# Peeling the first trip of the FFN loops on four engines, and thinning the semaphore waits in the FFN and in the router-logit path

A Trainium2 kernel in raw Bass, reviewed for correctness before it was run.

## The reference

~~~python
import numpy as np
import jax
import jax.numpy as jnp
def _softmax(x, axis=-1):
    return jax.nn.softmax(x, axis=axis)
def _gelu(x):
    return jax.nn.gelu(x, approximate=True)
def _silu(x):
    return jax.nn.silu(x)
def _sigmoid(x):
    return jax.nn.sigmoid(x)
def _layernorm(x, axis=-1, eps=1e-05):
    m = jnp.mean(x, axis=axis, keepdims=True)
    v = jnp.var(x, axis=axis, keepdims=True)
    return (x - m) / jnp.sqrt(v + eps)
def _scatter_add(tgt, idx, src, axis=0):
    return tgt.at[idx].add(src)
def _segment_sum(src, seg, n):
    return jax.ops.segment_sum(src, seg, n)
kernel_name = 'mk_adaln_d1_jaxref_r8_a07717'
def setup_inputs(seed: int=0):
    np.random.seed(seed)
    _w = jnp.asarray
    def _L0_attn_setup():
        import jax, jax.numpy as jnp
        import numpy as np
        H = 4
        def rmsnorm(x, scale, eps=1e-08):
            norm = jnp.linalg.norm(x, axis=-1, keepdims=True) / jnp.sqrt(jnp.float32(x.shape[-1]))
            return scale * (x / (norm + eps))
        def wkv_scan(q, k, v, w):
            B, T, _, D = q.shape
            qT = jnp.swapaxes(q, 0, 1)
            kT = jnp.swapaxes(k, 0, 1)
            vT = jnp.swapaxes(v, 0, 1)
            def step(carry, inp):
                A, z = carry
                qt, kt, vt = inp
                A = w[None, :, :, None] * A + kt[..., None] * vt[..., None, :]
                z = w[None] * z + kt
                S = jnp.einsum('bhd,bhde->bhe', qt, A)
                return ((A, z), (S, z))
            A0 = jnp.zeros((B, H, D, D), q.dtype)
            z0 = jnp.zeros((B, H, D), q.dtype)
            _, (S, Z) = jax.lax.scan(step, (A0, z0), (qT, kT, vT))
            return (jnp.swapaxes(S, 0, 1), jnp.swapaxes(Z, 0, 1))
        key = jax.random.key(seed)
        ks = jax.random.split(key, 12)
        B, T, C = (4, 256, 128)
        inv_sqrt_c = 1.0 / np.sqrt(C)
        return {'x': jax.random.normal(ks[0], (B, T, C), jnp.float32), 'time_decay': jax.random.normal(ks[1], (C,), jnp.float32) * 0.5, 'mix_q': jax.random.uniform(ks[2], (1, 1, C), jnp.float32), 'mix_k': jax.random.uniform(ks[3], (1, 1, C), jnp.float32), 'mix_v': jax.random.uniform(ks[4], (1, 1, C), jnp.float32), 'mix_g': jax.random.uniform(ks[5], (1, 1, C), jnp.float32), 'Wq': jax.random.normal(ks[6], (C, C), jnp.float32) * inv_sqrt_c, 'Wk': jax.random.normal(ks[7], (C, C), jnp.float32) * inv_sqrt_c, 'Wv': jax.random.normal(ks[8], (C, C), jnp.float32) * inv_sqrt_c, 'Wg': jax.random.normal(ks[9], (C, C), jnp.float32) * inv_sqrt_c, 'Wo': jax.random.normal(ks[10], (C, C), jnp.float32) * inv_sqrt_c, 'norm_scale': jnp.ones((C,), jnp.float32)}
    _L0_attn_in = _L0_attn_setup()
    def _L0_ffn_setup():
        import jax, jax.numpy as jnp
        import numpy as np
        B, T, C = (2, 128, 128)
        H = 512
        E_R, E_S, K = (8, 2, 2)
        def _rmsnorm(x, g):
            eps = jnp.finfo(x.dtype).eps
            return x * jax.lax.rsqrt(jnp.mean(x * x, axis=-1, keepdims=True) + eps) * g
        def _experts_mlp(x, g, W1, b1, W2, b2):
            xn = _rmsnorm(x, g)
            h = jnp.einsum('btc,ech->bteh', xn, W1) + b1
            h = jax.nn.gelu(h, approximate=False)
            return jnp.einsum('bteh,ehc->btec', h, W2) + b2
        key = jax.random.key(seed)
        ks = jax.random.split(key, 12)
        s = 0.02
        return {'u': jax.random.normal(ks[0], (B, T, C), dtype=jnp.float32), 'g_shared': jnp.ones((C,), jnp.float32), 'W1_s': jax.random.normal(ks[1], (E_S, C, H), jnp.float32) * s, 'b1_s': jax.random.normal(ks[2], (E_S, H), jnp.float32) * s, 'W2_s': jax.random.normal(ks[3], (E_S, H, C), jnp.float32) * s, 'b2_s': jax.random.normal(ks[4], (E_S, C), jnp.float32) * s, 'g_routed': jnp.ones((C,), jnp.float32), 'W1_r': jax.random.normal(ks[5], (E_R, C, H), jnp.float32) * s, 'b1_r': jax.random.normal(ks[6], (E_R, H), jnp.float32) * s, 'W2_r': jax.random.normal(ks[7], (E_R, H, C), jnp.float32) * s, 'b2_r': jax.random.normal(ks[8], (E_R, C), jnp.float32) * s, 'centroids': jax.random.normal(ks[9], (C, E_R), jnp.float32) * s}
    _L0_ffn_in = _L0_ffn_setup()
    _L0_c = _w((lambda *s: np.random.randn(*s).astype(np.float32) * 0.05)(16, 128))
    _L0_wmod = _w((lambda *s: np.random.randn(*s).astype(np.float32) * 0.05)(128, 6 * 128) * 128 ** (-0.5))
    _d = {'L0_attn_x': _L0_attn_in['x'], 'L0_attn_time_decay': _L0_attn_in['time_decay'], 'L0_attn_mix_q': _L0_attn_in['mix_q'], 'L0_attn_mix_k': _L0_attn_in['mix_k'], 'L0_attn_mix_v': _L0_attn_in['mix_v'], 'L0_attn_mix_g': _L0_attn_in['mix_g'], 'L0_attn_Wq': _L0_attn_in['Wq'], 'L0_attn_Wk': _L0_attn_in['Wk'], 'L0_attn_Wv': _L0_attn_in['Wv'], 'L0_attn_Wg': _L0_attn_in['Wg'], 'L0_attn_Wo': _L0_attn_in['Wo'], 'L0_attn_norm_scale': _L0_attn_in['norm_scale'], 'L0_ffn_g_shared': _L0_ffn_in['g_shared'], 'L0_ffn_W1_s': _L0_ffn_in['W1_s'], 'L0_ffn_b1_s': _L0_ffn_in['b1_s'], 'L0_ffn_W2_s': _L0_ffn_in['W2_s'], 'L0_ffn_b2_s': _L0_ffn_in['b2_s'], 'L0_ffn_g_routed': _L0_ffn_in['g_routed'], 'L0_ffn_W1_r': _L0_ffn_in['W1_r'], 'L0_ffn_b1_r': _L0_ffn_in['b1_r'], 'L0_ffn_W2_r': _L0_ffn_in['W2_r'], 'L0_ffn_b2_r': _L0_ffn_in['b2_r'], 'L0_ffn_centroids': _L0_ffn_in['centroids'], 'L0_c': _L0_c, 'L0_wmod': _L0_wmod}
    _x0 = _d['L0_attn_x']
    _d['L0_attn_x'] = jax.random.normal(jax.random.fold_in(jax.random.key(seed), 1), (16, 256, 128), dtype=_x0.dtype)
    del _x0
    return _d
def reference(L0_attn_x, L0_attn_time_decay, L0_attn_mix_q, L0_attn_mix_k, L0_attn_mix_v, L0_attn_mix_g, L0_attn_Wq, L0_attn_Wk, L0_attn_Wv, L0_attn_Wg, L0_attn_Wo, L0_attn_norm_scale, L0_ffn_g_shared, L0_ffn_W1_s, L0_ffn_b1_s, L0_ffn_W2_s, L0_ffn_b2_s, L0_ffn_g_routed, L0_ffn_W1_r, L0_ffn_b1_r, L0_ffn_W2_r, L0_ffn_b2_r, L0_ffn_centroids, L0_c, L0_wmod):
    def _L0_attn_ref(x, time_decay, mix_q, mix_k, mix_v, mix_g, Wq, Wk, Wv, Wg, Wo, norm_scale):
        import jax, jax.numpy as jnp
        import numpy as np
        H = 4
        def rmsnorm(x, scale, eps=1e-08):
            norm = jnp.linalg.norm(x, axis=-1, keepdims=True) / jnp.sqrt(jnp.float32(x.shape[-1]))
            return scale * (x / (norm + eps))
        def wkv_scan(q, k, v, w):
            B, T, _, D = q.shape
            qT = jnp.swapaxes(q, 0, 1)
            kT = jnp.swapaxes(k, 0, 1)
            vT = jnp.swapaxes(v, 0, 1)
            def step(carry, inp):
                A, z = carry
                qt, kt, vt = inp
                A = w[None, :, :, None] * A + kt[..., None] * vt[..., None, :]
                z = w[None] * z + kt
                S = jnp.einsum('bhd,bhde->bhe', qt, A)
                return ((A, z), (S, z))
            A0 = jnp.zeros((B, H, D, D), q.dtype)
            z0 = jnp.zeros((B, H, D), q.dtype)
            _, (S, Z) = jax.lax.scan(step, (A0, z0), (qT, kT, vT))
            return (jnp.swapaxes(S, 0, 1), jnp.swapaxes(Z, 0, 1))
        B, T, C = x.shape
        D = C // H
        xx = jnp.pad(x, ((0, 0), (1, 0), (0, 0)))[:, :-1]
        xq = x * mix_q + xx * (1.0 - mix_q)
        xk = x * mix_k + xx * (1.0 - mix_k)
        xv = x * mix_v + xx * (1.0 - mix_v)
        xg = x * mix_g + xx * (1.0 - mix_g)
        q = xq @ Wq.T
        k = xk @ Wk.T
        v = xv @ Wv.T
        g = jax.nn.sigmoid(xg @ Wg.T)
        q_exp = jnp.exp(rmsnorm(q, norm_scale))
        k_exp = jnp.exp(rmsnorm(k, norm_scale))
        w = jnp.exp(-jnp.exp(time_decay)).reshape(H, D)
        qh = q_exp.reshape(B, T, H, D)
        kh = k_exp.reshape(B, T, H, D)
        vh = v.reshape(B, T, H, D)
        S, Z = wkv_scan(qh, kh, vh, w)
        Z_scalar = jnp.sum(qh * Z, axis=-1, keepdims=True)
        att = (S / Z_scalar).reshape(B, T, C)
        att = g * att
        return att @ Wo.T
    def _L0_ffn_ref(u, g_shared, W1_s, b1_s, W2_s, b2_s, g_routed, W1_r, b1_r, W2_r, b2_r, centroids):
        import jax, jax.numpy as jnp
        import numpy as np
        B, T, C = (2, 128, 128)
        H = 512
        E_R, E_S, K = (8, 2, 2)
        def _rmsnorm(x, g):
            eps = jnp.finfo(x.dtype).eps
            return x * jax.lax.rsqrt(jnp.mean(x * x, axis=-1, keepdims=True) + eps) * g
        def _experts_mlp(x, g, W1, b1, W2, b2):
            xn = _rmsnorm(x, g)
            h = jnp.einsum('btc,ech->bteh', xn, W1) + b1
            h = jax.nn.gelu(h, approximate=False)
            return jnp.einsum('bteh,ehc->btec', h, W2) + b2
        h_s = _experts_mlp(u, g_shared, W1_s, b1_s, W2_s, b2_s).sum(axis=-2)
        scores = jax.nn.sigmoid(u @ centroids)
        gpk, i_topk = jax.lax.top_k(scores, K)
        gk = gpk / scores.sum(axis=-1, keepdims=True)
        routed_all = _experts_mlp(u, g_routed, W1_r, b1_r, W2_r, b2_r)
        routed_topk = jnp.take_along_axis(routed_all, i_topk[..., None], axis=2)
        h_r = (gk[..., None] * routed_topk).sum(axis=-2)
        return u + h_s + h_r
    x = L0_attn_x
    mod = (_silu(L0_c) @ L0_wmod).reshape(L0_c.shape[0], 6, 1, -1)
    sa, ca, ga, sb, cb, gb = (mod[:, 0], mod[:, 1], mod[:, 2], mod[:, 3], mod[:, 4], mod[:, 5])
    ga = (2 * (ga >= 0) - 1) * jnp.maximum(jnp.abs(ga), 0.25)
    gb = (2 * (gb >= 0) - 1) * jnp.maximum(jnp.abs(gb), 0.25)
    h = _layernorm(x, axis=-1) * (1 + ca) + sa
    x = x + ga * _L0_attn_ref(h, L0_attn_time_decay, L0_attn_mix_q, L0_attn_mix_k, L0_attn_mix_v, L0_attn_mix_g, L0_attn_Wq, L0_attn_Wk, L0_attn_Wv, L0_attn_Wg, L0_attn_Wo, L0_attn_norm_scale)
    h = _layernorm(x, axis=-1) * (1 + cb) + sb
    x = x + gb * _L0_ffn_ref(h, L0_ffn_g_shared, L0_ffn_W1_s, L0_ffn_b1_s, L0_ffn_W2_s, L0_ffn_b2_s, L0_ffn_g_routed, L0_ffn_W1_r, L0_ffn_b1_r, L0_ffn_W2_r, L0_ffn_b2_r, L0_ffn_centroids)
    return x
_drawn_inputs = setup_inputs
def setup_inputs(seed=0):
    import zlib
    import numpy as np
    out = dict(_drawn_inputs(seed))
    spreads = {'L0_attn_norm_scale': (1.0, 0.6),
     'L0_ffn_g_shared': (1.0, 0.6),
     'L0_ffn_g_routed': (1.0, 0.6)}
    factors = {'L0_attn_time_decay': 6.922,
     'L0_attn_mix_q': 8.0,
     'L0_attn_mix_k': 6.029,
     'L0_attn_mix_g': 4.112,
     'L0_attn_Wq': 4.719,
     'L0_attn_Wk': 3.794,
     'L0_ffn_W1_s': 2.936,
     'L0_ffn_b1_s': 8.0,
     'L0_ffn_W2_s': 2.85,
     'L0_ffn_b2_s': 8.0,
     'L0_ffn_W1_r': 8.0,
     'L0_ffn_b1_r': 8.0,
     'L0_ffn_W2_r': 8.0,
     'L0_ffn_b2_r': 44.936,
     'L0_ffn_centroids': 8.0}
    for name, (base, spread) in spreads.items():
        noise = np.random.default_rng([zlib.crc32(name.encode()), seed]).standard_normal(out[name].shape)
        drawn = base * np.exp(spread * noise) if base else spread * noise
        out[name] = jnp.asarray(drawn.astype(out[name].dtype))
    for name, factor in factors.items():
        out[name] = (out[name] * factor).astype(out[name].dtype)
    return out
~~~

## The kernel before

This version passed the check below.

Parts that the change does not touch are left out, as marked.

~~~python
import concourse.bass as bass
from concourse import mybir
from contextlib import ExitStack
F32 = mybir.dt.float32
I32 = mybir.dt.int32
U32 = mybir.dt.uint32
ALU = mybir.AluOpType
ACT = mybir.ActivationFunctionType
AX = mybir.AxisListType
P = 128
NB = 16
T = 256
C = 128
NH = 4
D = C // NH
NT = T // P
CH = 32
NCH = T // CH
BL = 8
NBL = T // BL
NE_S, NE_R = 2, 8
NE = NE_S + NE_R
HID = 512
HC = HID // P
FT = 512
NF = NB * T // FT
FS = FT // P
LN_EPS = 1e-5
RMS_EPS = 1e-8
FFN_EPS = 1.1920929e-07
LAG_OFF = [NBL * sum(BL - m for m in range(l)) for l in range(BL + 1)]
LAGS = LAG_OFF[BL]
PZW = LAGS + T
LG = PZW
STAGES = 9
# ... lines 36 to 45 left out
def pipeline(eng, step):
    first = STAGES - 1
    loops = (NB - first) // 4
    def fixed(i):
        step([Batch.at(i - s) if 0 <= i - s < NB else None for s in range(STAGES)])
    for i in range(first):
        fixed(i)
    with eng.Fori(0, loops) as j:
        for i in range(first, first + 4):
            step([Batch.at(i - s, j) for s in range(STAGES)])
    for i in range(first + 4 * loops, NB + STAGES - 1):
        fixed(i)
def adaln_kernel(nc, x, vecs, cT, wqkvg, wo, wmod, w1s, b1, w2s, b2, w1r, w2r, cent, out):
    ctx = ExitStack()
    with ctx:
        def sb(name, shape, dt=F32):
            return ctx.enter_context(nc.sbuf_tensor(name, shape, dt))
        def pb(name, shape):
            return ctx.enter_context(nc.psum_tensor(name, shape, F32))
        def sem(name):
            return ctx.enter_context(nc.semaphore(name))
        modrow_dram = nc.dram_tensor("modrow_dram", (NB, 4 * C), F32, kind="Internal").ap()
        vec = sb("vec", [P, 8])
        MIX = {"q": 1, "k": 2, "v": 3, "g": 4}
# ... lines 70 to 75 left out
        wm = sb("wm", [P, 6 * C])
        W1 = sb("W1", [P, NE, HID])
        W2 = sb("W2", [P, NE, HC, C])
        b1t = sb("b1t", [P, NE * HC])
        b2t = sb("b2t", [P, NE * C])
        centt = sb("centt", [P, NE_R])
        ident = sb("ident", [P, P])
# ... lines 83 to 104 left out
        def pbuf(name, shape, dt=F32):
            return scope.enter_context(nc.sbuf_tensor(name, shape, dt))
# ... lines 107 to 169 left out
        gate = sb("gate", [P, NB * NT, NE_R])
        hid = [sb(f"hid{i}", [P, HC, FT]) for i in range(2)]
        yb = [sb(f"yb{i}", [P, FS, C]) for i in range(2)]
        acc = sb("acc", [P, FS, C])
        grow = sb("grow", [P, 2, C])
        fout = sb("fout", [P, FS, C])
        psA = pb("psA", [P, 512])
        psQK = pb("psQK", [P, 512])
# ... lines 178 to 181 left out
        names = """passed_dve passed_pool passed_pe ld_w1 ld_w2 ld_c0 ld_c1 ld_c2 ld_out
# ... lines 183 to 189 left out
            w_mm x2_done ln2_st ln2_ag ln2_ve ln2_pow ln2_xn um_done u_done squ_done seu_done u_pow iru_done z_done gu_done fin_done
            t3_mm zTs_done zT_done lg_mm lg_done
            sig_done rt_a rt_b rt_c rt_d rt_e rt_f rt_g gate_done
            h_mm gelu_done y_mm yb_done acc_done grow_free gacc_done fout_done""".split()
        S = {n: sem(n) for n in names}
        ld_x = [sem(f"ld_x{i}") for i in range(2)]
        ld_xr = [sem(f"ld_xr{i}") for i in range(2)]
        ld_rows = [sem(f"ld_rows{i}") for i in range(4)]
        ld_g = sem("ld_g")
        st_o = sem("st_o")
        block = ctx.enter_context(nc.Block())
        @block.sync
        def _(sp):
            def load_x(b):
                if reached(b.n - 1):
                    sp.wait_ge(S["ln1_xn"], b.n - 1)
                sp.dma_start(xb[b.par][:], x[bass.ds(b.n, 1)].rearrange("o (t p) c -> p (o t) c", p=P))\
                  .then_inc(ld_x[b.par], 16)
            def load_xr(b):
                if reached(b.n - 1):
                    sp.wait_ge(S["x2_done"], b.n - 1)
                sp.dma_start(xr[b.par][:], x[bass.ds(b.n, 1)].rearrange("o (t p) c -> p (o t) c", p=P))\
                  .then_inc(ld_xr[b.par], 16)
            def load_rows(b):
                if reached(b.n - 3):
                    sp.wait_ge(S["gu_done"], b.n - 3)
                sp.dma_start(rows[b.quad][:].rearrange("p k c -> p (k c)"),
                             modrow_dram[bass.ds(b.n, 1), :].partition_broadcast(P)
                             .rearrange("p o n -> p (o n)")).then_inc(ld_rows[b.quad], 16)
            sp.dma_start(cTt[:], cT).then_inc(S["ld_c0"], 16)
            sp.dma_start(vec[:], vecs).then_inc(S["ld_c0"], 16)
            sp.dma_start(wm[:], wmod).then_inc(S["ld_c0"], 16)
            sp.dma_start(W4[:], wqkvg).then_inc(S["ld_c1"], 16)
            sp.dma_start(WoT[:], wo).then_inc(S["ld_c1"], 16)
            sp.dma_start(centt[:], cent).then_inc(S["ld_c1"], 16)
            sp.wait_ge(S["mod_row_st"], 3)
            sp.dma_start(modrow_dram, mrow[:].rearrange("b k c -> b (k c)")).then_inc(S["ld_out"], 16)
            sp.dma_start(b1t[:], b1).then_inc(S["ld_c2"], 16)
            sp.dma_start(b2t[:], b2.partition_broadcast(P)).then_inc(S["ld_c2"], 16)
            sp.dma_start(W1[:, 0:NE_S, :], w1s.rearrange("e c h -> c e h")).then_inc(S["ld_w1"], 16)
            sp.dma_start(W1[:, NE_S:NE, :], w1r.rearrange("e c h -> c e h")).then_inc(S["ld_w1"], 16)
            sp.dma_start(W2[:, 0:NE_S], w2s.rearrange("e (k p) c -> p e k c", p=P)).then_inc(S["ld_w2"], 16)
            sp.dma_start(W2[:, NE_S:NE], w2r.rearrange("e (k p) c -> p e k c", p=P)).then_inc(S["ld_w2"], 16)
            sp.wait_ge(S["ld_out"], 16)
            def step(st):
                if st[0] is not None:
                    load_x(st[0])
                if st[5] is not None:
                    load_xr(st[5])
                if st[4] is not None:
                    load_rows(st[4])
            pipeline(sp, step)
            sp.wait_ge(S["lg_done"], NB)
            with sp.Fori(0, NF) as f:
                sp.wait_ge(S["gacc_done"], f)
                sp.dma_start(grow[:], modrow_dram[bass.ds(2 * f, 2), 3 * C:4 * C].partition_broadcast(P)
                             ).then_inc(ld_g, 16)
                sp.wait_ge(S["fout_done"], f + 1)
                sp.dma_start(out[bass.ds(2 * f, 2)].rearrange("b (t p) c -> p (b t) c", p=P), fout[:])\
                  .then_inc(st_o, 16)
            sp.wait_ge(st_o, 16 * NF)
        @block.gpsimd
        def _(pool):
            pool.memset(ident[:], 0.0).then_inc(S["iota_done"], 1)
            pool.memset(blkones[:], 0.0).then_inc(S["iota_done"], 1)
            pool.memset(halfc[:], 0.5).then_inc(S["iota_done"], 1)
            pool.memset(nhalfc[:], -0.5).then_inc(S["iota_done"], 1)
            pool.iota(iota33[:], [[1, CH + 1]], base=0, channel_multiplier=0,
                      allow_small_or_imprecise_dtypes=True).then_inc(S["iota_done"], 1)
            pool.iota(iota_r[:], [[-1, CH]], base=CH - 1, channel_multiplier=0,
                      allow_small_or_imprecise_dtypes=True).then_inc(S["iota_done"], 1)
            pool.iota(iota8[:], [[1, NE_R]], base=0, channel_multiplier=0,
                      allow_small_or_imprecise_dtypes=True).then_inc(S["iota_done"], 1)
            pool.iota(it_s, [[0, T]], base=0, channel_multiplier=1).then_inc(S["iota_done"], 1)
            pool.iota(it_t, [[1, T]], base=0, channel_multiplier=0).then_inc(S["iota_done"], 1)
            pool.wait_ge(S["iota_done"], 9)
            pool.affine_select(out=ident[:], in_=ident[:], compare_op=ALU.not_equal, fill=1.0, base=0,
                               pattern=[[-1, P]], channel_multiplier=1).then_inc(S["iota_done"], 1)
            def powers(b):
                pool.wait_ge(S["ln1_ve"], b.n + 1)
                if reached(b.n - 1):
                    pool.wait_ge(S["ln1_xn"], b.n - 1)
                pool.tensor_tensor(rs1[b.par][:], ve1[b.par][:], nhalfc[:, 0:NT], ALU.pow).then_inc(S["ln1_pow"], 1)
            def mix(b):
                p = b.par
                pool.wait_ge(S["hT_done"], b.n + 1)
                if reached(b.n - 1):
                    pool.wait_ge(S["mix_qk"], 2 * (b.n - 1))
                    pool.wait_ge(S["mix_vg"], 2 * (b.n - 1))
                pool.tensor_tensor(dT[p][:], hT[p][:, 1:T + 1], hT[p][:, 0:T], ALU.subtract).then_inc(S["d_done"], 1)
                pool.wait_ge(S["d_done"], b.n + 1)
                pool.sem_inc(S["passed_pool"], 1)
                for n, c in enumerate("vg"):
                    pool.tensor_scalar(tv[p][:, n, :], dT[p][:], vec[:, MIX[c]:MIX[c] + 1], None, ALU.mult)\
                        .then_inc(S["tv_done"], 1)
                pool.wait_ge(S["tv_done"], 2 * b.n + 2)
                if reached(b.n - 1):
                    pool.wait_ge(S["proj_mm"], b.n - 1)
                for n, c in enumerate("vg"):
                    pool.tensor_tensor(xm[c][p][:], tv[p][:, n, :], hT[p][:, 0:T], ALU.add)\
                        .then_inc(S["mix_vg"], 1)
            def norms(b):
                pool.wait_ge(S["sq_done"], 4 * b.n + 4)
                if reached(b.n - 1):
                    pool.wait_ge(S["nre_done"], b.n - 1)
                pool.tensor_tensor(nrm[b.par][:], ssq[b.par][:], halfc[:], ALU.pow).then_inc(S["nrm_pow"], 1)
            def operands(b):
# ... lines 297 to 300 left out
                for name, c, side, table in (("q16", 16, 1, pw[:, 1:17]), ("k16", 16, 0, pwr[:, 16:32]),
                                             ("q8", 8, 1, pw[:, 1:9]), ("k8", 8, 0, pwr[:, 24:32])):
                    src = qk[p][:, 0:T] if side else qk[p][:, T:2 * T]
                    half = slice(c, 2 * c) if side else slice(0, c)
                    pool.tensor_tensor(
                        lo[name][p][:].rearrange("p (n s) -> p n s", s=2 * c)[:, :, half],
# ... lines 307 to 373 left out
        def _(act):
# ... lines 375 to 407 left out
            def scale_qk(b):
                p = b.par
                act.wait_ge(S["rqk_done"], b.n + 1)
                if reached(b.n - 1):
                    act.wait_ge(S["t2_mm"], b.n - 1)
                for n in range(4):
                    act.activation(qn[p][:, n, :], psQK[:, n * C:(n + 1) * C], ACT.Copy, scale=rqk[p][:, n:n + 1])\
                       .then_inc(S["qn_done"], 1)
            def exp_qk(b):
                p = b.par
                act.wait_ge(S["t2_mm"], b.n + 1)
                if reached(b.n - 1):
                    act.wait_ge(S["lvl_q"], 4 * (b.n - 1))
                    act.wait_ge(S["qz_done"], b.n - 1)
                    act.wait_ge(S["lag_done"], BL * (b.n - 1))
                    act.wait_ge(S["q32_done"], b.n - 1)
                    act.wait_ge(S["k32_done"], b.n - 1)
                act.activation(qk[p][:], psT[:], ACT.Exp, scale=vec[:, 5:6]).then_inc(S["qk_exp"], 1)
            def copy_chunks(b):
                p = b.par
                act.wait_ge(S["u_mm"], b.n + 1)
                if reached(b.n - 1):
                    act.wait_ge(S["scan_done"], b.n - 1)
                act.activation(ue[p][:].rearrange("p e j -> p j e"),
                               psA[:, 0:D * (NCH - 1)].rearrange("p (j e) -> p j e", e=D), ACT.Copy)\
                   .then_inc(S["u_cp"], 1)
                act.wait_ge(S["lvl_mm"], b.n + 1)
                if reached(b.n - 1):
                    act.wait_ge(S["s_mm"], b.n - 1)
                act.activation(sc[p][:], psL[:, 0:T], ACT.Copy).then_inc(S["sc16"], 1)
            def square_u(b):
                p = b.par
                act.wait_ge(S["u_done"], b.n + 1)
                if reached(b.n - 1):
                    act.wait_ge(S["seu_done"], b.n - 1)
                for t in range(NT):
                    if t or reached(b.n):
                        act.wait_ge(S["squ_done"], NT * b.n + t)
                    act.activation(squ[:], uu[p][:, t, :], ACT.Square, scale=float(C) ** -0.5,
                                   accum_out=ssu[p][:, t:t + 1]).then_inc(S["squ_done"], 1)
            def evac_z(b):
                p = b.par
                act.wait_ge(S["t3_mm"], b.n + 1)
                if reached(b.n - 1):
                    act.wait_ge(S["lg_mm"], b.n - 1)
                act.activation(zTs[p][:], psA[:, 0:T], ACT.Copy).then_inc(S["zTs_done"], 1)
                act.activation(zT[:, bass.ds(b.n * T, T)], psA[:, 0:T], ACT.Copy).then_inc(S["zT_done"], 1)
            def step(st):
                for s, work in ((1, evac_h), (7, evac_z), (2, evac_vg), (2, after_proj), (6, square_u),
                                (3, exp_qk), (2, scale_qk), (4, copy_chunks)):
                    if st[s] is not None:
                        work(st[s])
            act.wait_ge(S["ld_c1"], 48)
            act.wait_ge(S["mod_done"], 2)
            act.wait_ge(S["zero_done"], 10)
            pipeline(act, step)
            act.wait_ge(S["lg_done"], NB)
            act.activation(score[:].rearrange("p t e -> p (t e)"), lgt[:], ACT.Sigmoid).then_inc(S["sig_done"], 1)
            act.wait_ge(S["ld_c2"], 32)
            with act.Fori(0, NF) as f:
                for e in range(NE):
                    k = NE * f + e
                    for c in range(HC):
                        act.wait_ge(S["h_mm"], HC * k + c + 1)
                        act.wait_ge(S["y_mm"], k - 1 if e >= 2 else NE * f)
                        psH = psB[:, c * 512:(c + 1) * 512] if c < 3 else psL[:]
                        act.activation(hid[e % 2][:, c, :], psH, ACT.Gelu, bias=b1t[:, e * HC + c:e * HC + c + 1])\
                           .then_inc(S["gelu_done"], 1)
        @block.vector
        def _(dve):
            for p in range(2):
                dve.memset(hT[p][:, 0:1], 0.0).then_inc(S["zero_done"], 1)
                for n in lo:
                    dve.memset(lo[n][p][:], 0.0).then_inc(S["zero_done"], 1)
            dve.wait_ge(S["silu_exp"], 1)
            dve.tensor_scalar_add(silu_r[:], silu_e[:], 1.0).then_inc(S["silu_one"], 1)
            dve.wait_ge(S["silu_one"], 1)
            dve.reciprocal(silu_e[:], silu_r[:]).then_inc(S["silu_rec"], 1)
            dve.wait_ge(S["silu_rec"], 1)
            dve.tensor_tensor(siluT[:], silu_e[:], cTt[:], ALU.mult).then_inc(S["silu_done"], 1)
            dve.wait_ge(S["expd_done"], 1)
            dve.tensor_scalar(nexpd[:], expd[:], 1e30, -1.0, ALU.min, ALU.mult).then_inc(S["nexpd_done"], 1)
            dve.wait_ge(S["iota_done"], 9)
            for h in range(NH):
                dve.memset(blkones[h * D:(h + 1) * D, h * D:(h + 1) * D], 1.0).then_inc(S["consts_v"], 1)
            dve.tensor_tensor(it_x, it_s, it_t, ALU.bitwise_xor).then_inc(S["mask_a"], 1)
            dve.wait_ge(S["mask_a"], 1)
            dve.tensor_scalar(it_m, it_x, 24, 8, ALU.bitwise_and, ALU.bitwise_xor).then_inc(S["mask_b"], 1)
            dve.tensor_scalar(it_y, it_t, 8, 8, ALU.bitwise_and, ALU.bitwise_xor).then_inc(S["mask_b"], 1)
            dve.wait_ge(S["mask_b"], 2)
            dve.tensor_tensor(it_x, it_m, it_y, ALU.bitwise_or).then_inc(S["mask_c"], 1)
            dve.wait_ge(S["mask_c"], 1)
            dve.tensor_scalar(mask8[:], it_x, 0, None, ALU.is_equal).then_inc(S["mask_d"], 1)
            dve.wait_ge(S["pw_done"], 2)
            dve.tensor_copy(wrow[:], pw[:, 1:2].broadcast_to([P, T])).then_inc(S["tabs_done"], 1)
            dve.memset(w32[:, :, 0:1], 0.0).then_inc(S["consts_v"], 1)
            dve.tensor_copy(w32[:, :, 1:NCH - 1], pw[:, CH:CH + 1].unsqueeze(2).broadcast_to([P, D, NCH - 2]))\
                .then_inc(S["tabs_done"], 1)
            dve.wait_ge(S["mod_mm"], 3)
            dve.tensor_copy(modT[:, 0, :], psA[:, 0:NB]).then_inc(S["mod_done"], 1)
            dve.tensor_scalar_add(modT[:, 1, :], psA[:, NB:2 * NB], 1.0).then_inc(S["mod_done"], 1)
            mg = psQK[0:NB, :].rearrange("b (k c) -> b k c", c=C)
            dve.tensor_copy(mrow[:, 1, :], mg[:, 1, :]).then_inc(S["mod_row_st"], 1)
            dve.tensor_scalar_add(mrow[:, 2, :], mg[:, 2, :], 1.0).then_inc(S["mod_row_st"], 1)
            dve.tensor_scalar(msgn[:], mg[:, 0:4:3, :], 0.0, 2.0, ALU.is_ge, ALU.mult).then_inc(S["mod_row_a"], 1)
            dve.tensor_scalar(mneg[:], mg[:, 0:4:3, :], -1.0, 0.25, ALU.mult, ALU.max).then_inc(S["mod_row_a"], 1)
            dve.wait_ge(S["mod_row_a"], 2)
            dve.tensor_tensor(mabs[:], mg[:, 0:4:3, :], mneg[:], ALU.max).then_inc(S["mod_row_b"], 1)
            dve.wait_ge(S["mod_row_b"], 1)
            dve.scalar_tensor_tensor(mrow[:, 0:4:3, :], msgn[:], 1.0, mabs[:], ALU.subtract, ALU.mult)\
                .then_inc(S["mod_row_st"], 1)
            dve.wait_ge(S["ld_w1"], 32)
            dve.tensor_scalar(W1[:, 0:NE_S, :], W1[:, 0:NE_S, :], vec[:, 6:7], None, ALU.mult)\
                .then_inc(S["w1g_done"], 1)
            dve.tensor_scalar(W1[:, NE_S:NE, :], W1[:, NE_S:NE, :], vec[:, 7:8], None, ALU.mult)\
                .then_inc(S["w1g_done"], 1)
            dve.wait_ge(S["consts_v"], NH + 1)
# ... lines 525 to 571 left out
            def operands(b):
# ... lines 573 to 596 left out
                for l in range(BL):
                    dst = pz[p][:, LAG_OFF[l]:LAG_OFF[l + 1]].rearrange("p (n s) -> p n s", s=BL - l)
                    if l == 0:
                        ins = dve.tensor_tensor(dst, q3, k3, ALU.mult)
                    else:
                        ins = dve.scalar_tensor_tensor(dst, k3[:, :, 0:BL - l], pw[:, l:l + 1], q3[:, :, l:BL],
                                                       ALU.mult, ALU.mult)
# ... lines 604 to 672 left out
            def finish_u(b):
# ... lines 674 to 678 left out
                if reached(b.n - 1):
                    dve.wait_ge(S["lg_done"], b.n - 1)
                dve.reciprocal(iru[b.quad][:], ru[p][:]).then_inc(S["iru_done"], 1)
                if reached(b.n - 1):
# ... lines 683 to 686 left out
            def logits(b):
                dve.wait_ge(S["lg_mm"], b.n + 1)
                dve.wait_ge(S["iru_done"], b.n + 1)
                for t in range(NT):
                    ins = dve.tensor_scalar(lgt[:, bass.ds(b.n * (NT * NE_R) + t * NE_R, NE_R)],
                                            psB[:, LG + t * NE_R:LG + (t + 1) * NE_R], iru[b.quad][:, t:t + 1], None,
                                            ALU.mult)
                ins.then_inc(S["lg_done"], 1)
            def step(st):
                for s, work in ((5, sum_up), (6, residual), (0, ln1_stats), (1, mix_qk), (6, ln2_apply),
                                (0, ln1_apply), (8, logits), (2, turn_v), (6, mean_square), (2, qk_norm),
                                (6, finish_u), (3, operands), (4, chunk_states), (4, lag_sums)):
                    if st[s] is not None:
                        work(st[s])
            pipeline(dve, step)
            NTT = NB * NT
            dve.wait_ge(S["sig_done"], 1)
            dve.tensor_reduce(ssc[:], score[:], AX.X, ALU.add).then_inc(S["rt_a"], 1)
            for t in range(NTT):
                dve.max(top[:, t, :], score[:, t, :]).then_inc(S["rt_b"], 1)
            dve.wait_ge(S["rt_a"], 1)
            dve.reciprocal(rsc[:], ssc[:]).then_inc(S["rt_c"], 1)
            dve.wait_ge(S["rt_b"], NTT)
            for t in range(NTT):
                dve.max_index(topi[:, t, :], top[:, t, :], score[:, t, :]).then_inc(S["rt_d"], 1)
            dve.wait_ge(S["rt_c"], 1)
            dve.wait_ge(S["rt_d"], NTT)
            dve.tensor_copy(topf[:], topi[:, :, 0:2]).then_inc(S["rt_e"], 1)
            dve.tensor_tensor(gk[:], top[:, :, 0:2], rsc[:].unsqueeze(2).broadcast_to([P, NTT, 2]), ALU.mult)\
                .then_inc(S["rt_e"], 1)
            dve.wait_ge(S["rt_e"], 2)
            for n in range(2):
                dve.tensor_tensor(hot[:, n], iota8[:].unsqueeze(1).broadcast_to([P, NTT, NE_R]),
                                  topf[:, :, n:n + 1].broadcast_to([P, NTT, NE_R]), ALU.is_equal)\
                    .then_inc(S["rt_f"], 1)
            dve.wait_ge(S["rt_f"], 2)
            for n in range(2):
                dve.tensor_tensor(hot[:, n], hot[:, n], gk[:, :, n:n + 1].broadcast_to([P, NTT, NE_R]), ALU.mult)\
                    .then_inc(S["rt_g"], 1)
            dve.wait_ge(S["rt_g"], 2)
            dve.tensor_tensor(gate[:], hot[:, 0], hot[:, 1], ALU.add).then_inc(S["gate_done"], 1)
            dve.wait_ge(S["gate_done"], 1)
            dve.wait_ge(S["ld_c2"], 32)
            gate_f = gate[:].rearrange("p t e -> p (t e)")
            with dve.Fori(0, NF) as f:
                for e in range(NE):
                    k = NE * f + e
                    psY = (psA, psQK)[e % 2]
                    dve.wait_ge(S["y_mm"], k + 1)
                    dve.wait_ge(S["acc_done"], FS * (k - 1) if e >= 2 else FS * NE * f)
                    dve.tensor_tensor(yb[e % 2][:], psY[:].rearrange("p (t c) -> p t c", c=C),
                                      b2t[:, e * C:(e + 1) * C].unsqueeze(1).broadcast_to([P, FS, C]), ALU.add)\
                        .then_inc(S["yb_done"], 1)
                    dve.wait_ge(S["yb_done"], k + 1)
                    if e:
                        dve.wait_ge(S["acc_done"], FS * k)
                    else:
                        dve.wait_ge(S["fout_done"], f)
                    for t in range(FS):
                        if e == 0:
                            ins = dve.tensor_copy(acc[:, t, :], yb[0][:, t, :])
                        elif e < NE_S:
                            ins = dve.tensor_tensor(acc[:, t, :], acc[:, t, :], yb[e % 2][:, t, :], ALU.add)
                        else:
                            g = gate_f[:, bass.ds(f * (FS * NE_R) + (t * NE_R + e - NE_S), 1)]
                            ins = dve.scalar_tensor_tensor(acc[:, t, :], yb[e % 2][:, t, :], g, acc[:, t, :],
                                                           ALU.mult, ALU.add)
                        ins.then_inc(S["acc_done"], 1)
                dve.wait_ge(ld_g, 16 * (f + 1))
                dve.wait_ge(S["acc_done"], FS * NE * (f + 1))
                dve.tensor_tensor(acc[:].rearrange("p (b t) c -> p b t c", t=NT),
                                  acc[:].rearrange("p (b t) c -> p b t c", t=NT),
                                  grow[:].unsqueeze(2).broadcast_to([P, 2, NT, C]), ALU.mult)\
                    .then_inc(S["gacc_done"], 1)
                dve.wait_ge(S["gacc_done"], f + 1)
                dve.wait_ge(st_o, 16 * f)
                dve.tensor_tensor(fout[:].rearrange("p t c -> p (t c)"), acc[:].rearrange("p t c -> p (t c)"),
                                  Fin[:, bass.ds(f * (FS * C), FS * C)], ALU.add).then_inc(S["fout_done"], 1)
        @block.tensor
        def _(pe):
            def mm(dst, lhsT, rhs, start=True, stop=True):
                return pe.matmul(dst, lhsT, rhs, start=start, stop=stop)
            pe.wait_ge(S["ld_c0"], 48)
            pe.wait_ge(S["silu_done"], 1)
            mm(psA[:, 0:NB], wm[:, 0:C], siluT[:]).then_inc(S["mod_mm"], 1)
            mm(psA[:, NB:2 * NB], wm[:, C:2 * C], siluT[:]).then_inc(S["mod_mm"], 1)
            mm(psQK[0:NB, :], siluT[:], wm[:, 2 * C:6 * C]).then_inc(S["mod_mm"], 1)
            pe.wait_ge(S["iota_done"], 10)
            pe.wait_ge(S["ld_c1"], 48)
            pe.wait_ge(S["consts_v"], NH + 1)
            pe.wait_ge(S["mod_done"], 2)
            pe.wait_ge(S["mod_row_st"], 3)
            def turn_x(b):
                pe.wait_ge(S["ln1_xn"], b.n + 1)
                if reached(b.n):
                    pe.wait_ge(S["hT_done"], b.n)
                if reached(b.n - 3):
                    pe.wait_ge(S["u_cp"], b.n - 3)
                for t in range(NT):
                    ins = pe.transpose(psA[:, t * P:(t + 1) * P], xn[b.par][:, t, :], ident[:])
                ins.then_inc(S["t1_mm"], 1)
            def project(b):
                p = b.par
                pe.wait_ge(S["mix_qk"], 2 * b.n + 2)
                pe.wait_ge(S["mix_vg"], 2 * b.n + 2)
                if reached(b.n):
                    pe.wait_ge(S["qn_done"], 4 * b.n)
                    pe.wait_ge(S["vc_done"], b.n)
                    pe.wait_ge(S["eg_done"], b.n)
                if reached(b.n - 2):
                    pe.wait_ge(S["ssum_done"], b.n - 2)
                for n, c in enumerate("qk"):
                    for t in range(NT):
                        o = (2 * n + t) * C
                        mm(psQK[:, o:o + C], xm[c][p][:, t * P:(t + 1) * P], W4[:, n, :])
                mm(psV[:, 0:T], W4[:, 2, :], xm["v"][p][:])
                mm(psV[:, T:2 * T], W4[:, 3, :], xm["g"][p][:]).then_inc(S["proj_mm"], 1)
            def turn_qk(b):
                pe.wait_ge(S["qn_done"], 4 * b.n + 4)
                if reached(b.n - 2):
                    pe.wait_ge(S["x2_done"], b.n - 2)
                if reached(b.n):
# ... lines 809 to 812 left out
            def scores(b):
# ... lines 814 to 839 left out
                if reached(b.n - 3):
                    pe.wait_ge(S["lg_done"], b.n - 3)
                pe.wait_ge(S["lag_done"], BL * b.n + BL)
                pe.wait_ge(S["qz_done"], b.n + 1)
# ... lines 844 to 850 left out
                ins.then_inc(S["bc_mm"], 1)
            def attend(b):
                p = b.par
                pe.wait_ge(S["sc_done"], b.n + 1)
                pe.wait_ge(S["scan_done"], b.n + 1)
                pe.wait_ge(S["q32_done"], b.n + 1)
                pe.wait_ge(S["vc_done"], least(b.n + 3))
                pe.wait_ge(S["eg_done"], least(b.n + 3))
                if reached(b.n):
                    pe.wait_ge(S["ssum_done"], b.n)
                pe.sem_inc(S["passed_pe"], 1)
                st_j = Ast[p][:].rearrange("p e j -> p j e")
                for j in range(NCH):
                    js = slice(j * CH, (j + 1) * CH)
                    for h in range(NH):
                        hs = slice(h * D, (h + 1) * D)
                        dst = psV[hs, j * CH:(j + 1) * CH]
                        ins = mm(dst, vT[b.quad][hs, js], sc[p][hs, js], start=True, stop=(j == 0))
                        if j:
                            ins = mm(dst, st_j[hs, j - 1, :], q32[b.quad][hs, js], start=False, stop=True)
                ins.then_inc(S["s_mm"], 1)
            def out_proj(b):
                p = b.par
                pe.wait_ge(S["att_done"], b.n + 1)
                pe.wait_ge(S["wog_done"], b.n + 1)
                pe.wait_ge(S["qk_exp"], least(b.n + 3))
                if reached(b.n):
                    pe.wait_ge(S["x2_done"], b.n)
                for t in range(NT):
                    ins = mm(psT[:, t * P:(t + 1) * P], att[p][:, t * P:(t + 1) * P], wog[p][:])
                ins.then_inc(S["w_mm"], 1)
            def turn_z(b):
                pe.wait_ge(S["z_done"], b.n + 1)
                pe.wait_ge(S["hT_done"], least(b.n + 7))
                pe.wait_ge(S["u_cp"], least(b.n + 3))
                if reached(b.n):
                    pe.wait_ge(S["zT_done"], b.n)
                for t in range(NT):
                    ins = pe.transpose(psA[:, t * P:(t + 1) * P], zz[b.par][:, t, :], ident[:])
                ins.then_inc(S["t3_mm"], 1)
            def route(b):
                pe.wait_ge(S["zTs_done"], b.n + 1)
                pe.wait_ge(S["lagmul"], (BL - 1) * least(b.n + 4))
                if reached(b.n):
                    pe.wait_ge(S["lg_done"], b.n)
                for t in range(NT):
                    ins = mm(psB[:, LG + t * NE_R:LG + (t + 1) * NE_R], zTs[b.par][:, t * P:(t + 1) * P], centt[:])
                ins.then_inc(S["lg_mm"], 1)
            def step(st):
                for s, work in ((5, attend), (6, out_proj), (1, turn_x), (7, turn_z), (2, project), (3, turn_qk),
                                (8, route), (4, scores)):
                    if st[s] is not None:
                        work(st[s])
            pipeline(pe, step)
            pe.wait_ge(S["w1g_done"], 2)
            pe.wait_ge(S["ld_w2"], 32)
            pe.wait_ge(S["zT_done"], NB)
            pe.wait_ge(S["lg_done"], NB)
            pe.wait_ge(S["lagmul"], (BL - 1) * NB)
            with pe.Fori(0, NF) as f:
                def up(e):
                    k = NE * f + e
                    for c in range(HC):
                        psH = psB[:, c * 512:(c + 1) * 512] if c < 3 else psL[:]
                        pe.wait_ge(S["gelu_done"], HC * (k - 1) + c + 1 if e else HC * k)
                        mm(psH, W1[:, e, c * P:(c + 1) * P], zT[:, bass.ds(f * FT, FT)]).then_inc(S["h_mm"], 1)
                def down(e):
                    k = NE * f + e
                    pe.wait_ge(S["gelu_done"], HC * (k + 1))
                    if e >= 2:
                        pe.wait_ge(S["yb_done"], k - 1)
                    else:
                        pe.wait_ge(S["yb_done"], NE * f)
                    psY = (psA, psQK)[e % 2]
                    for t in range(FS):
                        for c in range(HC):
                            ins = mm(psY[:, t * C:(t + 1) * C], hid[e % 2][:, c, t * P:(t + 1) * P], W2[:, e, c, :],
                                     start=(c == 0), stop=(c == HC - 1))
                    ins.then_inc(S["y_mm"], 1)
                up(0)
                for e in range(NE):
                    if e + 1 < NE:
                        up(e + 1)
                    down(e)
def least(n):
    return min(n, NB) if isinstance(n, int) else n
def launch_inputs(a):
    import numpy as np
    def flat(name):
        return a["L0_attn_" + name].reshape(-1)
    vecs = np.stack([flat("time_decay"), flat("mix_q"), flat("mix_k"), flat("mix_v"), flat("mix_g"),
                     flat("norm_scale"), a["L0_ffn_g_shared"], a["L0_ffn_g_routed"]], axis=1)
    b1 = np.concatenate([a["L0_ffn_b1_s"], a["L0_ffn_b1_r"]]).reshape(NE * HC, P).T
    b2 = np.concatenate([a["L0_ffn_b2_s"], a["L0_ffn_b2_r"]]).reshape(1, NE * C)
    return {
        "x": a["L0_attn_x"], "vecs": vecs, "cT": a["L0_c"].T,
        "wqkvg": np.stack([a["L0_attn_W" + n].T for n in "qkvg"], axis=1),
        "wo": a["L0_attn_Wo"].T, "wmod": a["L0_wmod"],
        "w1s": a["L0_ffn_W1_s"], "b1": b1, "w2s": a["L0_ffn_W2_s"], "b2": b2,
        "w1r": a["L0_ffn_W1_r"], "w2r": a["L0_ffn_W2_r"], "cent": a["L0_ffn_centroids"],
    }
def kernel(**inputs):
    import numpy as np
    import concourse.bacc as bacc
    from concourse.bass_utils import run_bass_kernel_spmd
    nc = bacc.Bacc("TRN2", target_bir_lowering=False, num_devices=1)
    given = launch_inputs({k: np.asarray(v) for k, v in inputs.items()})
    arrays, args = {}, {}
    for name, a in given.items():
        a = np.ascontiguousarray(a)
        arrays[f"in_{name}"] = a
        args[name] = nc.dram_tensor(f"in_{name}", a.shape, mybir.dt.from_np(a.dtype), kind="ExternalInput").ap()
    args["out"] = nc.dram_tensor("out_0", (NB, T, C), F32, kind="ExternalOutput").ap()
    adaln_kernel(nc, **args)
    r = run_bass_kernel_spmd(nc, [arrays], core_ids=[0])
    return r.results[0]["out_0"]
~~~

## The change

The change removes waits that cost issue time without ordering anything new. Trip 0 of the FFN loop is issued outside the loop on the sync, scalar, vector and tensor engines, so waits for a count of zero can be left out through `reached(...)`. In the batch pipeline, the waits on `lg_mm` in `evac_z` and on `lg_done` in `route` are dropped, because other waits and program order on the tensor engine are taken to imply them.

~~~diff
--- before.py
+++ after.py
@@ -239,15 +239,19 @@
                 if st[4] is not None:
                     load_rows(st[4])
             pipeline(sp, step)
             sp.wait_ge(S["lg_done"], NB)
-            with sp.Fori(0, NF) as f:
-                sp.wait_ge(S["gacc_done"], f)
+            def ffn_step(f):
+                if reached(f):
+                    sp.wait_ge(S["gacc_done"], f)
                 sp.dma_start(grow[:], modrow_dram[bass.ds(2 * f, 2), 3 * C:4 * C].partition_broadcast(P)
                              ).then_inc(ld_g, 16)
                 sp.wait_ge(S["fout_done"], f + 1)
                 sp.dma_start(out[bass.ds(2 * f, 2)].rearrange("b (t p) c -> p (b t) c", p=P), fout[:])\
                   .then_inc(st_o, 16)
+            ffn_step(0)
+            with sp.Fori(1, NF) as f:
+                ffn_step(f)
             sp.wait_ge(st_o, 16 * NF)
         @block.gpsimd
         def _(pool):
             pool.memset(ident[:], 0.0).then_inc(S["iota_done"], 1)
@@ -447,10 +451,8 @@
                                    accum_out=ssu[p][:, t:t + 1]).then_inc(S["squ_done"], 1)
             def evac_z(b):
                 p = b.par
                 act.wait_ge(S["t3_mm"], b.n + 1)
-                if reached(b.n - 1):
-                    act.wait_ge(S["lg_mm"], b.n - 1)
                 act.activation(zTs[p][:], psA[:, 0:T], ACT.Copy).then_inc(S["zTs_done"], 1)
                 act.activation(zT[:, bass.ds(b.n * T, T)], psA[:, 0:T], ACT.Copy).then_inc(S["zT_done"], 1)
             def step(st):
                 for s, work in ((1, evac_h), (7, evac_z), (2, evac_vg), (2, after_proj), (6, square_u),
@@ -463,17 +465,21 @@
             pipeline(act, step)
             act.wait_ge(S["lg_done"], NB)
             act.activation(score[:].rearrange("p t e -> p (t e)"), lgt[:], ACT.Sigmoid).then_inc(S["sig_done"], 1)
             act.wait_ge(S["ld_c2"], 32)
-            with act.Fori(0, NF) as f:
+            def ffn_step(f):
                 for e in range(NE):
                     k = NE * f + e
                     for c in range(HC):
                         act.wait_ge(S["h_mm"], HC * k + c + 1)
-                        act.wait_ge(S["y_mm"], k - 1 if e >= 2 else NE * f)
+                        if reached(k - 1 if e >= 2 else NE * f):
+                            act.wait_ge(S["y_mm"], k - 1 if e >= 2 else NE * f)
                         psH = psB[:, c * 512:(c + 1) * 512] if c < 3 else psL[:]
                         act.activation(hid[e % 2][:, c, :], psH, ACT.Gelu, bias=b1t[:, e * HC + c:e * HC + c + 1])\
                            .then_inc(S["gelu_done"], 1)
+            ffn_step(0)
+            with act.Fori(1, NF) as f:
+                ffn_step(f)
         @block.vector
         def _(dve):
             for p in range(2):
                 dve.memset(hT[p][:, 0:1], 0.0).then_inc(S["zero_done"], 1)
@@ -727,22 +733,24 @@
             dve.tensor_tensor(gate[:], hot[:, 0], hot[:, 1], ALU.add).then_inc(S["gate_done"], 1)
             dve.wait_ge(S["gate_done"], 1)
             dve.wait_ge(S["ld_c2"], 32)
             gate_f = gate[:].rearrange("p t e -> p (t e)")
-            with dve.Fori(0, NF) as f:
+            def ffn_step(f):
                 for e in range(NE):
                     k = NE * f + e
                     psY = (psA, psQK)[e % 2]
                     dve.wait_ge(S["y_mm"], k + 1)
-                    dve.wait_ge(S["acc_done"], FS * (k - 1) if e >= 2 else FS * NE * f)
+                    if reached(FS * (k - 1) if e >= 2 else FS * NE * f):
+                        dve.wait_ge(S["acc_done"], FS * (k - 1) if e >= 2 else FS * NE * f)
                     dve.tensor_tensor(yb[e % 2][:], psY[:].rearrange("p (t c) -> p t c", c=C),
                                       b2t[:, e * C:(e + 1) * C].unsqueeze(1).broadcast_to([P, FS, C]), ALU.add)\
                         .then_inc(S["yb_done"], 1)
                     dve.wait_ge(S["yb_done"], k + 1)
                     if e:
                         dve.wait_ge(S["acc_done"], FS * k)
                     else:
-                        dve.wait_ge(S["fout_done"], f)
+                        if reached(f):
+                            dve.wait_ge(S["fout_done"], f)
                     for t in range(FS):
                         if e == 0:
                             ins = dve.tensor_copy(acc[:, t, :], yb[0][:, t, :])
                         elif e < NE_S:
@@ -758,11 +766,15 @@
                                   acc[:].rearrange("p (b t) c -> p b t c", t=NT),
                                   grow[:].unsqueeze(2).broadcast_to([P, 2, NT, C]), ALU.mult)\
                     .then_inc(S["gacc_done"], 1)
                 dve.wait_ge(S["gacc_done"], f + 1)
-                dve.wait_ge(st_o, 16 * f)
+                if reached(16 * f):
+                    dve.wait_ge(st_o, 16 * f)
                 dve.tensor_tensor(fout[:].rearrange("p t c -> p (t c)"), acc[:].rearrange("p t c -> p (t c)"),
                                   Fin[:, bass.ds(f * (FS * C), FS * C)], ALU.add).then_inc(S["fout_done"], 1)
+            ffn_step(0)
+            with dve.Fori(1, NF) as f:
+                ffn_step(f)
         @block.tensor
         def _(pe):
             def mm(dst, lhsT, rhs, start=True, stop=True):
                 return pe.matmul(dst, lhsT, rhs, start=start, stop=stop)
@@ -890,10 +902,8 @@
                 ins.then_inc(S["t3_mm"], 1)
             def route(b):
                 pe.wait_ge(S["zTs_done"], b.n + 1)
                 pe.wait_ge(S["lagmul"], (BL - 1) * least(b.n + 4))
-                if reached(b.n):
-                    pe.wait_ge(S["lg_done"], b.n)
                 for t in range(NT):
                     ins = mm(psB[:, LG + t * NE_R:LG + (t + 1) * NE_R], zTs[b.par][:, t * P:(t + 1) * P], centt[:])
                 ins.then_inc(S["lg_mm"], 1)
             def step(st):
@@ -906,22 +916,25 @@
             pe.wait_ge(S["ld_w2"], 32)
             pe.wait_ge(S["zT_done"], NB)
             pe.wait_ge(S["lg_done"], NB)
             pe.wait_ge(S["lagmul"], (BL - 1) * NB)
-            with pe.Fori(0, NF) as f:
+            def ffn_step(f):
                 def up(e):
                     k = NE * f + e
                     for c in range(HC):
                         psH = psB[:, c * 512:(c + 1) * 512] if c < 3 else psL[:]
-                        pe.wait_ge(S["gelu_done"], HC * (k - 1) + c + 1 if e else HC * k)
+                        if reached(HC * (k - 1) + c + 1 if e else HC * k):
+                            pe.wait_ge(S["gelu_done"], HC * (k - 1) + c + 1 if e else HC * k)
                         mm(psH, W1[:, e, c * P:(c + 1) * P], zT[:, bass.ds(f * FT, FT)]).then_inc(S["h_mm"], 1)
                 def down(e):
                     k = NE * f + e
                     pe.wait_ge(S["gelu_done"], HC * (k + 1))
                     if e >= 2:
-                        pe.wait_ge(S["yb_done"], k - 1)
+                        if reached(k - 1):
+                            pe.wait_ge(S["yb_done"], k - 1)
                     else:
-                        pe.wait_ge(S["yb_done"], NE * f)
+                        if reached(NE * f):
+                            pe.wait_ge(S["yb_done"], NE * f)
                     psY = (psA, psQK)[e % 2]
                     for t in range(FS):
                         for c in range(HC):
                             ins = mm(psY[:, t * C:(t + 1) * C], hid[e % 2][:, c, t * P:(t + 1) * P], W2[:, e, c, :],
@@ -931,8 +944,11 @@
                 for e in range(NE):
                     if e + 1 < NE:
                         up(e + 1)
                     down(e)
+            ffn_step(0)
+            with pe.Fori(1, NF) as f:
+                ffn_step(f)
 def least(n):
     return min(n, NB) if isinstance(n, int) else n
 def launch_inputs(a):
     import numpy as np
~~~

## The check

The check is the build for the chip, then a run in the instruction-level simulator with its race detector on. The run must end, and the outputs must be finite and agree with the reference within bounds. The ways it can end:

A. it passes
B. a data race: two accesses to the same memory (SBUF, PSUM or DRAM) that nothing orders, a PSUM bank conflict among them
C. a semaphore race: a wait that different increments can meet, or an increment or clear that is not ordered with a wait and can change what the wait sees
D. deadlock or hang: instructions wait on each other for ever, whether the build finds the cycle, the simulator stops, or the run times out
E. NaN or inf turns up in an output or on the way
F. wrong values: finite, but they differ from the reference by more than the check allows
G. a read of memory that was never written or still holds another tile's data, or an access out of bounds
H. the build refuses the kernel: no space, an operand or instruction that the hardware rules do not allow, or a check of the builder such as low-precision accumulation
I. the chip stops the program with an error

## The review, before the run

**Peeled FFN loops.** `ffn_step(0)` followed by `Fori(1, NF)` runs the same eight trips, so every increment total is unchanged (`y_mm` 80, `h_mm` and `gelu_done` 320, `acc_done` 320, `fout_done` 8).
- - The calls to `reached` now drop only waits whose target is 0 at f = 0: `gacc_done`, `y_mm` for e < 2, `acc_done` for e < 2, `fout_done`, `st_o`, `gelu_done` for e = 0, and `yb_done` for e < 2.
- At e = 2 the targets are k − 1 = 1 and FS·1 = 4, so those waits stay. A wait for zero orders nothing, so the omissions lose nothing.
- `bass.ds` with an integer start is already used by the fixed ticks of `pipeline`. Safe, assuming `reached` tests for a positive integer or a symbolic value, as its other uses suggest.

**`evac_z` without `lg_mm`.** ACT writes `zTs[b.par]`, last read by `route(b-2)`. That route runs at PE tick b+6, and `turn_z(b)` runs at tick b+7.
- ACT still waits for `t3_mm >= b+1`, signalled by `turn_z(b)`. PE completes matmuls in program order, as the Trainium skill's TensorE page states, and the kernel already relies on that by signalling only the last instruction of a group.
- The reads of `zTs` are therefore finished. Safe for every b, tail included.

**`route` without `lg_done`.** This is the place that deserves the least trust. `route(b)` writes `psB[:, LG + t * NE_R:...]`, one fixed set of 16 columns (1408 to 1423, in the third bank) with no double buffering. DVE's `logits(b-1)` reads the same columns. What still orders that read before the next write?

- *b ≤ 12:* on PE, `scores(b+3)` runs at tick b+7, one tick before `route(b)`. It waits `lg_done >= (b+3) - 3 = b`. Covered.
- *b = 13, 14:* `scores` has ended (batch 15 ran at tick 19, asking for only 12). In the same tick `turn_z(b+1)` precedes `route(b)` and waits `z_done >= b+2`. `finish_u(b+1)` waits `lg_done >= b`, apparently before it signals `z_done`. Covered if `z_done` is signalled there, in the omitted lines.
- *b = 15:* tick 23 holds only stage 8. No `turn_z(16)` and no later `scores` exist. The waits left in `route` are `zTs_done >= 16` and `lagmul >= (BL-1) * least(19)` = 112.
  - The `lagmul` count is capped at batch 15, whose lag work belongs to stage 4 at tick 19.
  - `zTs_done` 16 comes from `evac_z(15)`, which waits only for `t3_mm >= 16`, from `turn_z(15)`.
  - `turn_z(15)` comes before `route(14)` in PE order at tick 22, so it cannot imply anything about `logits(14)`, which waits for `lg_mm >= 15` from `route(14)`.

On the tail, PE may therefore issue `route(14)` and then `route(15)` as soon as ACT has copied `zTs`, while DVE is still reading batch 14's logits from those columns. No path runs from `logits(14)` to `route(15)`. The removed line asked for `lg_done >= 15`, which was exactly that edge.

It is an unordered PSUM read and write at the same addresses, in the same bank and quadrants. The Trainium skill's PSUM page says hardware raises a collision when such accesses coincide.

The timing may be kind. The ACT copy of 256 columns is longer than two 8-column DVE operations, so values might come out right. A detector that follows semaphore order should still report the pair.

**Other points.** `turn_z`'s waits on psA (`hT_done`, `u_cp`, `zT_done`) are unchanged. No increment moved. No cycle is possible, since waits were only removed. Shapes, dtypes, buffer sizes and arithmetic are untouched.

Chances: A 9%, B 84%, C 2%, D 1%, E 0.5%, F 1.5%, G 0.5%, H 1%, I 0.5%.

Forecast: B.

## The result

The version failed with a data race.

~~~text
PsumBankConflict: PSUM bank conflict (core 0): DVE READ(psB) and the earlier PE WRITE(psB) both use PSUM bank 6, partitions 0-31, and nothing orders them: the earlier instruction is PE instruction #2771 and engine DVE is only synchronized with PE instructions through #2769. Two engines may not access one 2048-byte PSUM bank within the same 32-partition quadrant at the same time, reads included and whether or not their bytes overlap (here partitions 0-127 on PE and 0-127 on DVE): the bank is one single-ported RAM per partition and the hardware does not arbitrate. On trn2 the NEFF runs to completion and NRT reports TRAINIUM_NC_ERROR_TYPE_PSUM_COLLISION (NRT_EXEC_COMPLETED_WITH_ERR, code 1004), a colliding read can return corrupted data and a colliding Activation or DVE write is mostly dropped; measured for every pairing of a PE write, an Activation read or write and a DVE read or write in one block, clean across quadrants and across banks. Order the two with a semaphore wait, or put them on different banks. (neuron-cc's scheduler fences such pairs, in a pass concourse does not run; Tile serializes the accesses to each PSUM bank.)
Prior Instruction I-6964 :  PE Matmult out=[dt.float32@psB_set+1416:[[1536, 128], [1, 8]]] in=[dt.float32@centt_set:[[8, 128], [1, 8]], dt.float32@zTs1_set+128:[[256, 128], [1, 128]]] start_tensor_calc=True stop_tensor_calc=True tile_size=(128, 128) tile_position=(0, 0)  update:S[lg_mm]++1
Current Instruction I-3708 : DVE TensorScalarPtr wait:S[iru_done]>=15 out=[dt.float32@lgt_set+224:[[256, 128], [1, 8]]] in=[dt.float32@psB_set+1408:[[1536, 128], [1, 8]], dt.float32@iru2_set:[[2, 128], [1, 1]]] op0=AluOpType.mult reverse0=False op1=AluOpType.bypass reverse1=False apply_transpose=False is_tensor_scalar_addr=False is_scalar_tensor_tensor=False is_tensor_tensor_scan=False negate_second_output=False 
~~~

## The repair

A later version passed the same check. Against the failing version:

~~~diff
--- before.py
+++ after.py
@@ -897,18 +897,20 @@
                 pe.wait_ge(S["u_cp"], least(b.n + 3))
                 if reached(b.n):
                     pe.wait_ge(S["zT_done"], b.n)
                 for t in range(NT):
                     ins = pe.transpose(psA[:, t * P:(t + 1) * P], zz[b.par][:, t, :], ident[:])
                 ins.then_inc(S["t3_mm"], 1)
             def route(b):
                 pe.wait_ge(S["zTs_done"], b.n + 1)
                 pe.wait_ge(S["lagmul"], (BL - 1) * least(b.n + 4))
+                if isinstance(b.n, int) and reached(b.n):
+                    pe.wait_ge(S["lg_done"], b.n)
                 for t in range(NT):
                     ins = mm(psB[:, LG + t * NE_R:LG + (t + 1) * NE_R], zTs[b.par][:, t * P:(t + 1) * P], centt[:])
                 ins.then_inc(S["lg_mm"], 1)
             def step(st):
                 for s, work in ((5, attend), (6, out_proj), (1, turn_x), (7, turn_z), (2, project), (3, turn_qk),
                                 (8, route), (4, scores)):
                     if st[s] is not None:
                         work(st[s])
             pipeline(pe, step)
~~~

## Why

**The fault.** `route(b)` writes one fixed block of psB for every batch, `psB[:, LG + t * NE_R:LG + (t + 1) * NE_R]`. `LAG_OFF[8]` is 32 · 36 = 1152, so `LG` is 1152 + 256 = 1408 and the block is columns 1408 to 1423. `logits(b)` on the vector engine reads the same columns. `route(b)` may therefore write only when `lg_done` has reached b. The change deleted the two lines that said so, joined here:

`if reached(b.n): pe.wait_ge(S["lg_done"], b.n)`

**What replaced it, and where that ends.**
- For b = 1 to 12, `scores(b+3)` runs on PE one tick earlier and waits for `lg_done` ≥ b. Batch 15 is the last to reach `scores`, at tick 19, and it asks for 12.
- For b = 13 and 14, `turn_z(b+1)` precedes `route(b)` in the same tick and waits for `z_done` ≥ b + 2. `finish_u(b+1)` waits for `lg_done` ≥ b. That it signals `z_done` afterwards lies in omitted lines, but no earlier pair was reported.
- For b = 15, tick 23 holds stage 8 only. `route(15)` waits for `zTs_done` ≥ 16 and `lagmul` ≥ 7 · 16 = 112. The first leads back to `turn_z(15)`, which PE issues before `route(14)`. The second belongs to stage 4, tick 19. Neither depends on `logits(14)`.

**The message.** The read writes `lgt_set+224`; 224 / 16 = 14, so it is `logits(14)` at t = 0. It waits for `iru_done` ≥ 15 and, by the code, for `lg_mm` ≥ 15. Each `route` raises `lg_mm` once, on its last matmul, so the fifteenth increment is the second matmul of `route(14)`. That fits PE #2769.

Nothing stands between `route(14)` and `route(15)` in PE order, so #2770 and #2771 fit the two matmuls of `route(15)`. The reported write reads `zTs1_set+128`, the odd buffer at t = 1, and goes to column 1416. It shares no byte with the t = 0 read, but it shares the bank. By the code, the t = 0 matmul just before it overwrites the very columns being read.

**The repair.** Its two added lines, joined here, are the whole of it:

`if isinstance(b.n, int) and reached(b.n): pe.wait_ge(S["lg_done"], b.n)`

Stage 8 has symbolic batches 0 to 7 in the loop (ticks 8 to 15) and integer batches 8 to 15 in the fixed ticks 16 to 23. The wait thus returns for batches 8 to 15, and at b = 15 it asks for 15, met only when the last read of `logits(14)` is done. This is a true order, not a silenced check. It cannot block: `logits(14)` needs only `route(14)` and earlier work. Batches 0 to 7 stay without the wait: batch 0 has no earlier read to wait for, and the others are covered by `scores(b+3)`.

By the counts above only b = 15 needs the wait; a version with it there alone is not run.

**Not involved.** The peeled FFN loops, their `reached` guards and the deletion of the `lg_mm` wait in `evac_z` all remain in the version that passed.

**Not settled.** The check stopped at the conflict, so no outputs of the failing version were compared. Whether batch 14's logits would have come out wrong is not shown.

## On a chip

Yes, it can do harm: nothing in the program keeps `route(15)` out of the bank while `logits(14)` reads it, and if the matmuls land first, `logits(14)` scales batch 15's matmul output in place of batch 14's. The tool message and the Trainium skill's page "PSUM — Partial Sum Buffer" both say that overlapping accesses by two engines to one bank and quadrant raise a collision error and can return wrong data to the reader. Whether the two would coincide on a given chip run is not shown.

## The review in hindsight

The review named the fault and the letter. The deciding step was following each implied order to its last batch instead of stopping at the steady state: "*b = 15:* tick 23 holds only stage 8. No `turn_z(16)` and no later `scores` exist." It then showed that both waits left in `route(15)` lead back to work issued before `route(14)`. The tool reported exactly that pair, `logits(14)` against `route(15)`.

One remark is weaker: "The timing may be kind. The ACT copy of 256 columns is longer than two 8-column DVE operations". It compares two durations but not their starts: the ACT copy waits only for `turn_z(15)`, which PE issues before `route(14)`. The message calls the PE write the earlier of the two, which speaks against kind timing in the simulator, though no values were compared. The forecast did not rest on the remark: the review expected a detector that follows semaphore order to report the pair all the same.

## What to carry to other kernels

When a wait is dropped from a software pipeline because other waits imply it, name the instruction that implies it for every batch, and work the last ticks out one by one. An order borrowed from a later batch's stage vanishes where that batch does not exist, and a count capped with something like `least(...)` stops advancing there. A single-buffered PSUM block needs the reader-to-next-write edge on every trip, and two engines that nothing orders in one bank and quadrant can conflict even on different columns.
